# A change to a kernel

A Trainium2 kernel in raw Bass. Each change is traced through the code before it is run; then its result is given, and at the end why.

## The inputs

From the reference program:

~~~python
kernel_name = 'mk_xattn_ffn_d2_seqx_r8_ca89b7'
~~~

The reference program's inputs, by name, type and shape:

~~~text
x: float32 [64, 128, 128]
fside_BxSxS_0: float32 [64, 128, 128]
ctx_1024: float32 [64, 120, 128]
L0_xattn_Wq: float32 [128, 128]
L0_xattn_bq: float32 [128]
L0_xattn_Wk: float32 [128, 128]
L0_xattn_bk: float32 [128]
L0_xattn_Wv: float32 [128, 128]
L0_xattn_bv: float32 [128]
L0_xattn_Wp: float32 [128, 128]
L0_xattn_bp: float32 [128]
L0_ffn_wqkv: float32 [24, 128]
L0_ffn_w1: float32 [8, 704, 128]
L0_ffn_w2: float32 [8, 128, 352]
L1_xattn_W_q: float32 [128, 128]
L1_xattn_b_q: float32 [128]
L1_xattn_W_k: float32 [128, 128]
L1_xattn_b_k: float32 [128]
L1_xattn_W_v: float32 [128, 128]
L1_xattn_b_v: float32 [128]
L1_xattn_W_o: float32 [128, 128]
L1_xattn_b_o: float32 [128]
L1_ffn_Wg: float32 [8, 128]
L1_ffn_bg: float32 [8]
L1_ffn_W1: float32 [8, 64, 128]
L1_ffn_W2: float32 [8, 128, 64]
~~~

## The kernel

This version passes the check below. Parts that the changes do not touch are left out, as marked.

~~~python
import concourse.bass as bass
from concourse import mybir
from contextlib import ExitStack, contextmanager
import numpy as np
F32 = mybir.dt.float32
BF16 = mybir.dt.bfloat16
I32 = mybir.dt.int32
ACT = mybir.ActivationFunctionType
ALU = mybir.AluOpType
AX = mybir.AxisListType
B, S, D = 64, 128, 128
H, DH = 16, 8
SC = 120
E = 8
GB = 4
NG = B // GB
# ... lines 17 to 30 left out
    def sem(name):
        held.append(nc.alloc_semaphore(tag + name))
        return held[-1]
# ... lines 34 to 36 left out
class Group:
    def __init__(self, pair, par):
        self.pair, self.par = pair, par
    def __add__(self, k):
        t = self.par + k
        return Group(self.pair + t // 2 if t // 2 else self.pair, t % 2)
    @property
    def n(self):
        return self.pair * 2 + self.par
    @property
    def exists(self):
        return not isinstance(self.pair, int) or 0 <= self.n < NG
def wait(eng, sem, value):
    if isinstance(value, int) and value <= 0:
        return
    eng.wait_ge(sem, value)
def wait_apart(eng, sem, value, passed):
    if isinstance(value, int):
        return wait(eng, sem, value)
    eng.wait_ge(sem, value)
    eng.sem_inc(passed, 1)
# ... lines 58 to 60 left out
def attention_layer(nc, x_in, x_out, side_t_in, ctx_in, ctx_t_in, layer, consts, route, stacks, ys=None, expert_w=None):
    first = layer == 0
# ... lines 63 to 71 left out
    ident, ident_bf, wq, wk, wv, wo, bq, bk, bv_bc, bo_bc, half_neg = consts
    q_scr = nc.dram_tensor(tag + "q_rows", (2, 2, NPART, NPART, DH, H, 2, S), BF16, kind="Internal").ap()
    k_scr = nc.dram_tensor(tag + "k_rows", (2, 2, NPART, DH, H, 2, NK), BF16, kind="Internal").ap()
    NX = 6 if first else 7
# ... lines 76 to 124 left out
    with ExitStack() as c:
        sb = lambda name, shape, dt=F32: c.enter_context(nc.sbuf_tensor(tag + name, shape, dt))
        pb = lambda name, shape, dt=F32: c.enter_context(nc.psum_tensor(tag + name, shape, dt))
        sem = c.enter_context(phase_semaphores(nc, tag))
        two = lambda f: [f(0), f(1)]
        x_t = [sb(f"x{i}", [S, GB, D]) for i in range(NX)]
# ... lines 131 to 133 left out
        mv = sb("mv", [S, GB, 2])
        rstd = sb("rstd", [S, GB])
        xn = sb("xn", [S, GB, D])
# ... lines 137 to 154 left out
        out_t = two(lambda p: sb(f"out{p}", [S, GB, D]))
# ... lines 156 to 160 left out
        x_loaded = two(lambda p: sem(f"x_loaded{p}"))
        src_loaded = [sem(f"src_loaded{i}") for i in range(NS)]
        if first:
            ctx_loaded, ctx_T_loaded = two(lambda p: sem(f"ctx_loaded{p}")), two(lambda p: sem(f"ctx_T_loaded{p}"))
            ctx_cast = sem("ctx_cast")
        stored = two(lambda p: sem(f"stored{p}"))
        if not first:
            gathered = [two(lambda p: sem(f"gathered{p}{k}")) for k in range(TOP)]
# ... lines 169 to 172 left out
        aggregated, rstd_ready, normed = sem("aggregated"), sem("rstd_ready"), sem("normed")
        stats_ready, eps_added = sem("stats_ready"), sem("eps_added")
        misc_filled, misc_emptied = sem("misc_filled"), two(lambda p: sem(f"misc_emptied{p}"))
        q_split, k_split, v_ctx_ready = sem("q_split"), sem("k_split"), sem("v_ctx_ready")
        res_ready, split_step = sem("res_ready"), sem("split_step")
        q_cleared, first_split, steps = sem("q_cleared"), sem("first_split"), [0]
        passed = sem("passed")
        stack_filled = two(lambda p: sem(f"stack_filled{p}"))
# ... lines 181 to 194 left out
        def emptied(eng, gj, name, b=0):
            n = job_done(gj, name, b) - 1
            if n >= 0:
                eng.wait_ge(misc_emptied[n % 2], n // 2 + 1)
        if first:
            rt = Router(nc, c, route, sem, out_t, passed, emptied)
# ... lines 201 to 204 left out
        def _(sp):
            def load_x(gl):
                q = gl.par
                emptied(sp, gl + -NX, "OP")
                if not first:
                    wait(sp, gathered[0][q], gl.pair * GB * 16)
                sp.dma_start(x_t[gl.n % NX][:], x_in[gl.n]).then_inc(x_loaded[q], 16)
# ... lines 212 to 222 left out
            def load_expert_weights():
                sp.wait_ge(max_filled, NG * GB * MT_PER_B)
                sp.wait_ge(sc_filled, NG * UPS * len(CHUNKS))
                sp.dma_start(stacks.w1(), expert_w[0]).then_inc(route.w1_loaded, 16)
                sp.dma_start(stacks.w2(), expert_w[1]).then_inc(route.w2_loaded, 16)
            def zero_spare_rows():
                for k in range(E):
                    sp.dma_start(route.xs[SPARE + k * S:SPARE + (k + 1) * S], route.zeros[:]).then_inc(route.zeroed, 16)
            def zero_end_rows():
                sp.wait_ge(route.ends_ready, 1)
                for e in range(E):
                    row = sp.value_load(route.end_row[0:1, e:e + 1], min_val=e * REGION, max_val=e * REGION + TOKENS)
                    sp.dma_start(route.xs[bass.ds(row, S)], route.zeros[:]).then_inc(route.zeroed, 16)
            def step(g):
# ... lines 237 to 246 left out
                def scratch_free(gs, pr):
                    if gs.exists:
                        wait(sp, st_loaded[gs.par][pr], (gs.pair + 1) * 16 * 2 * NPART)
# ... lines 250 to 268 left out
                def store(gs):
                    emptied(sp, gs, "OP")
                    sp.dma_start(x_out[gs.n], out_t[gs.par][:]).then_inc(stored[gs.par], 16)
# ... lines 272 to 322 left out
            sp.wait_ge(stored[0], NG // 2 * 16)
            sp.wait_ge(stored[1], NG // 2 * 16)
        @block.gpsimd
        def _(pool):
# ... lines 327 to 340 left out
            def gather(g4, first_one, last_one):
                if not g4.exists:
                    return
                if first_one == 0:
                    pool.wait_ge(x_loaded[g4.par], (g4.pair + 1) * 16)
                else:
                    pool.wait_ge(gathered[0][g4.par], (g4.pair + 1) * GB * 16)
                for b, k in [(b, k) for k in range(TOP) for b in range(GB)][first_one:last_one]:
                    nc.gpsimd.indirect_dma_start(
                        out=x_t[g4.n % NX][:, b], out_offset=None, in_=ys,
                        in_offset=bass.IndirectOffsetOnAxis(ap=route.slots_all[:, g4.n, b, k:k + 1], axis=0),
                        compute_op=ALU.add).then_inc(gathered[k][g4.par], 16)
            def step(g):
# ... lines 354 to 359 stand in the diff
                        pool.wait_ge(ctx_cast, g2.n + 1)
                        split([kf[:], ctx_T[g2.par][:]], k_parts, k_split, (g2.n - 1) * 4)
                    if g3.exists:
                        wait_apart(pool, aggregated, g3.n + 1, passed)
                        nc.gpsimd.tensor_scalar(rstd[:], mv[:, :, 1], EPS, None, ALU.add).then_inc(eps_added, 1)
                        wait_apart(pool, eps_added, g3.n + 1, passed)
                        nc.gpsimd.tensor_tensor(rstd[:], rstd[:], half_neg[:], ALU.pow).then_inc(rstd_ready, 1)
                    if g1.exists:
                        wait_apart(pool, pv_done, (g1.n - 1) * UPS, passed)
                        wait_apart(pool, ctx_loaded[g1.par], (g1.pair + 1) * 16, passed)
                        nc.gpsimd.tensor_copy(
                            v_t[1][g1.par][:, :, :, 0:DH],
                            ctx_t[g1.par][:].rearrange("s b (h d) -> s b h d", d=DH)).then_inc(v_ctx_ready, 1)
                    if later:
# ... lines 374 to 395 stand in the diff
                        for b in range(GB):
# ... lines 397 to 407 stand in the diff
                        nc.gpsimd.tensor_scalar(rstd[:], mv[:, :, 1], EPS, None, ALU.add).then_inc(eps_added, 1)
                        wait(pool, eps_added, g3.n + 1)
                        nc.gpsimd.tensor_tensor(rstd[:], rstd[:], half_neg[:], ALU.pow).then_inc(rstd_ready, 1)
                    if g3.n == 0:
                        deviation()
                    if later:
                        emptied(pool, g2, "QP")
# ... lines 415 to 420 left out
                        split([kf[:]], k_parts, k_split, (g3.n - 1) * 4)
                    if g3.exists and g3.n > 0:
                        deviation()
                    gather(g + 4, GB, GB * TOP)
                    if g.exists:
                        pool.wait_ge(normed, g.n + 1)
                        r = x_t[g.n % NX]
# ... lines 428 to 435 stand in the diff
            if first:
                rt.scattering_done(pool)
        @block.scalar
        def _(act):
            def evac(g, k, job):
                _, _, name, b = job
                gj = g + job_group(*job)
                act.wait_ge(misc_filled, job_no(g, k) + 1)
                misc, bank_emptied = misc_banks[job_no(g, k) % 2], misc_emptied[job_no(g, k) % 2]
                n0 = KEYS[0]
                by_batch = lambda n: misc[:, 0:GB * n].rearrange("r (b s) -> r b s", b=GB)
# ... lines 447 to 457 left out
                elif name == "MT":
                    pr = b // 2
                    if (gj + -1).exists:
                        act.wait_ge(shift_loaded[(gj + -1).par][pr], ((gj + -1).pair + 1) * 32)
# ... lines 462 to 474 left out
            def cast_context(g2):
                act.wait_ge(ctx_T_loaded[g2.par], (g2.pair + 1) * 16)
# ... lines 477 to 513 left out
        def _(dve):
# ... lines 515 to 528 left out
            def evac(g, k, job):
# ... lines 530 to 532 left out
                misc, bank_emptied = misc_banks[job_no(g, k) % 2], misc_emptied[job_no(g, k) % 2]
                if name == "XT":
                    nc.vector.tensor_copy(xnT[:], misc[:]).then_inc(bank_emptied, 1)
                elif name == "VP":
                    n = KEYS[0]
                    wait(dve, pv_done, (gj.n - 1) * UPS)
                    nc.vector.tensor_tensor(
# ... lines 540 to 542 left out
                        ALU.add).then_inc(bank_emptied, 1)
                elif name == "OB":
# ... lines 545 to 549 left out
                    nc.vector.tensor_tensor(att[:, b], o_v[:, :, 0:DH], rden[:].unsqueeze(2).to_broadcast([S, H, DH]),
                                            ALU.mult).then_inc(bank_emptied, 1)
                elif name == "AT":
                    nc.vector.tensor_copy(attT[:], misc[:]).then_inc(bank_emptied, 1)
                elif name == "OP":
                    dve.wait_ge(res_ready, gj.n + 1)
                    wait(dve, stored[gj.par], gj.pair * 16)
                    nc.vector.tensor_tensor(out_t[gj.par][:].rearrange("s b d -> s (b d)"), misc[:],
                                            x_t[gj.n % NX][:].rearrange("s b d -> s (b d)"), ALU.add).then_inc(bank_emptied, 1)
            def statistics(g3, part):
                if part == 0:
                    if first:
                        dve.wait_ge(x_loaded[g3.par], (g3.pair + 1) * 16)
                    else:
                        dve.wait_ge(gathered[1][g3.par], (g3.pair + 1) * GB * 16)
                    wait(dve, aggregated, g3.n)
                if part < 2:
                    for b in range(2 * part, 2 * part + 2):
                        nc.vector.bn_stats(stats[:, b], x_t[g3.n % NX][:, b]).then_inc(stats_ready, 1)
                else:
                    wait_apart(dve, stats_ready, (g3.n + 1) * GB, passed)
                    if first:
                        wait(dve, normed, g3.n)
                    for b in range(GB):
                        last = nc.vector.bn_aggr(mv[:, b], stats[:, b])
                    last.then_inc(aggregated, 1)
            def normalise(g3, part):
                if part == 0:
                    dve.wait_ge(rstd_ready, g3.n + 1)
                    wait(dve, misc_filled, job_done(g3 + -1, "XT"))
                for b in range(2 * part, 2 * part + 2):
                    last = nc.vector.tensor_scalar(xn[:, b], x_t[g3.n % NX][:, b], mv[:, b, 0:1], rstd[:, b:b + 1],
                                                   ALU.subtract, ALU.mult)
                if part == 1:
                    last.then_inc(normed, 1)
            if first:
                INPUT_STAGES = {
                    (0, 3): (statistics, 0), (1, 0): (statistics, 1), (1, 1): (statistics, 2),}
            else:
                INPUT_STAGES = {(2, 0): (statistics, 0), (2, 1): (statistics, 1), (3, 0): (statistics, 2),
# ... lines 590 to 615 left out
            def split_first_group(g0):
                if first:
                    emptied(dve, g0, "KP")
                    dve.wait_ge(ctx_cast, 1)
                    split_first([kf[:], ctx_T[0][:]], k_parts, k_split)
                emptied(dve, g0, "QP")
                dve.wait_ge(k_split, 1)
                split_first([qf[:]], q_parts, q_split)
            def split_first_keys(g0):
                emptied(dve, g0, "KP")
                split_first([kf[:]], k_parts, k_split)
            def between(g, u, k):
                if (u, k) in INPUT_STAGES and (g + 3).exists:
                    stage, part = INPUT_STAGES[u, k]
                    stage(g + 3, part)
                if first and (u, k) in ROUTE_STAGES:
# ... lines 632 to 637 stand in the diff
                    clear_rest(1)
                    set_ones(1)
                if not first and g.n == -3:
                    split_first_keys(g + 3)
                if not first and g.n == -2:
                    split_first_group(g + 2)
                for u in range(UPS):
                    for what, i in UNIT:
                        if what == "job":
                            for k, j in jobs_at(g, u, i, ON_DVE):
                                evac(g, k, j)
                        elif what == "max":
                            if g1.exists:
                                row_maxima(g1, u // 2, (u % 2) * MT_PER_U + i)
                            between(g, u, i)
                    if u % 4 == 3 and g1.exists:
                        shift_parts(g1, u // 4)
                    if first and (g.n, u) == (NG, 4):
                        for k in range(TOP):
                            rt.normalise(dve, nc.vector, g + -1, k)
                if first and g.n == -2:
                    split_first_group(g + 2)
            run_steps(dve, step, LAST_STEP)
            if first:
                rt.tile_table(dve)
        @block.tensor
        def _(pe):
            mm = nc.tensor.matmul
            def fill(g, k, job):
                _, _, name, b = job
                gj = g + job_group(*job)
                n = job_no(g, k)
                misc = misc_banks[n % 2]
                wait(pe, misc_emptied[n % 2], n // 2)
                if name in ("RX", "RQ", "RC"):
                    rt.fill(pe, gj, name, misc).then_inc(misc_filled, 1)
                    return
                if name == "XT":
                    pe.wait_ge(normed, gj.n + 1)
# ... lines 677 to 705 left out
            def scores(g, u, i):
# ... lines 707 to 709 left out
                if i == 0 and hf == 0 and b % 2 == 0:
                    pe.wait_ge(shift_loaded[p][b // 2], (g.pair + 1) * 32)
# ... lines 712 to 718 left out
            def max_tile(g, b, k):
                p = g.par
                i = mx_no(g, b, k)
                if k == 0 and b % 2 == 0:
                    pe.wait_ge(st_loaded[p][b // 2], (g.pair + 1) * 16 * 2 * NPART)
# ... lines 724 to 768 left out
def constants(nc, c, w_attn, b_attn, b_rows, wqkv_t, route):
    sb = lambda name, shape, dt=F32: c.enter_context(nc.sbuf_tensor("C_" + name, shape, dt))
    ident, ident_bf, half_neg = sb("ident", [128, 128]), sb("ident_bf", [128, 128], BF16), sb("half_neg", [S, GB])
    w, bias, bias_bc = sb("w", [D, 8, D]), sb("bias", [D, 4]), sb("bias_bc", [S, 4, D])
    route.ident, route.half_neg = ident, half_neg
    route.before, route.ones, route.wT = sb("before", [128, 128], BF16), sb("ones", [128, 128], BF16), sb("wT", [D, 3 * E])
    with ExitStack() as p:
        sem = p.enter_context(phase_semaphores(nc, "C_"))
# ... lines 777 to 779 left out
        def _(sp):
            sp.dma_start(bias[:], b_attn).then_inc(bias_loaded, 16)
            sp.dma_start(w[:], w_attn).then_inc(route.consts_loaded, 16)
            sp.dma_start(bias_bc[:], b_rows.unsqueeze(0).to_broadcast([S, 4, D])).then_inc(route.consts_loaded, 16)
# ... lines 784 to 804 left out
        def _(dve):
            dve.wait_ge(made, 1)
            nc.vector.tensor_copy(ident_bf[:], ident[:])
            dve.wait_ge(bias_loaded, 16)
            for layer in range(2):
                nc.vector.tensor_scalar(bias[:, 2 * layer:2 * layer + 1], bias[:, 2 * layer:2 * layer + 1], float(DH) ** -0.5, None, ALU.mult)
    return [(ident, ident_bf, *(w[:, 4 * layer + i] for i in range(4)), bias[:, 2 * layer:2 * layer + 1],
             bias[:, 2 * layer + 1:2 * layer + 2], bias_bc[:, 2 * layer], bias_bc[:, 2 * layer + 1], half_neg) for layer in range(2)]
TOKENS = B * S
F = 352
# ... lines 815 to 820 stand in the diff
ROUTED_ROWS = SPARE + E * S
FC = (F + 127) // 128
FP = FC * 128
def loop_groups(eng, step):
    for n in range(-3, 2):
        step(Group(n // 2, n % 2))
    with eng.Fori(1, NG // 2 - 2) as pair:
        step(Group(pair, 0))
        step(Group(pair, 1))
    for n in range(NG - 4, NG + 2):
        step(Group(n // 2, n % 2))
class Router:
    def __init__(self, nc, c, route, sem, out_t, passed, emptied):
        self.nc, self.route = nc, route
        self.out_t, self.passed, self.emptied = out_t, passed, emptied
# ... lines 836 to 842 stand in the diff
        self.max, self.sum, self.weighted, self.logits = (sb(n, [S, GB, E]) for n in ("max", "sum", "weighted", "logits"))
        self.top, self.top_i = sb("top", [S, GB, 8]), sb("top_i", [S, GB, 8], mybir.dt.uint32)
        self.idx_f, self.gap, self.e2 = sb("idx_f", [S, GB, TOP]), sb("gap", [S, GB]), sb("e2", [S, GB])
        self.den, self.g0 = sb("den", [S, GB]), sb("g0", [S, GB])
        self.picked, self.picked_pos = sb("picked", [S, GB, TOP, E]), sb("picked_pos", [S, GB, TOP, E])
        self.hits = sb("hits", [S, GB, E], BF16)
        self.ranks, self.pos = sb("ranks", [S, GB + 1, E]), sb("pos", [S, GB, E])
# ... lines 850 to 859 stand in the diff
        ins.then_inc(self.order, 1)
    def after(self, dve, g, result):
        wait_apart(dve, self.order, g.n * len(self.CHAIN) + self.CHAIN.index(result) + 1, self.passed)
    def statistics(self, dve, g, part):
        if part == 0:
            self.emptied(dve, g, "OP")
            wait(dve, self.aggregated, g.n)
        if part < 2:
            for b in range(2 * part, 2 * part + 2):
# ... lines 869 to 885 stand in the diff
            q, k = self.qkv[:, :, 0:E], self.qkv[:, :, E:2 * E]
            self.emptied(dve, g, "RQ")
            self.made(v.tensor_tensor(self.products[:], q.unsqueeze(3).to_broadcast(full),
                                      k.unsqueeze(2).to_broadcast(full), ALU.mult))
        elif part == 1:
            self.after(dve, g, "products")
            self.made(v.tensor_reduce(self.max[:], self.products[:], AX.X, ALU.max))
        else:
            self.after(dve, g, "max")
            v.tensor_tensor(self.products[:], self.products[:], self.max[:].unsqueeze(3).to_broadcast(full),
                            ALU.subtract).then_inc(self.shifted, 1)
    def weigh(self, dve, g, part):
        v, full = self.nc.vector, [S, GB, E, E]
        if part == 0:
            wait_apart(dve, self.exp_ready, g.n + 1, self.passed)
# ... lines 901 to 903 left out
    def form_logits(self, dve, g, part):
# ... lines 905 to 917 left out
    def pick(self, dve, g, part):
        v, picks = self.nc.vector, [S, GB, TOP, E]
        if part == 0:
            self.after(dve, g, "top")
            v.tensor_tensor(self.gap[:], self.top[:, :, 1], self.top[:, :, 0], ALU.subtract).then_inc(self.gap_ready, 1)
# ... lines 923 to 931 left out
        else:
            self.after(dve, g, "picked")
            v.tensor_tensor(self.hits[:], self.picked[:, :, 0], self.picked[:, :, 1], ALU.add).then_inc(self.hits_ready, 1)
    def form_slots(self, dve, g, part):
        v, picks = self.nc.vector, [S, GB, TOP, E]
        if part == 0:
            wait_apart(dve, self.e2_ready, g.n + 1, self.passed)
            v.tensor_scalar(self.den[:], self.e2[:], 1.0, None, ALU.add)
            self.emptied(dve, g, "RC")
            self.made(v.tensor_tensor(self.pos[:], self.ranks[:, 0:GB],
                                      self.route.count[:].unsqueeze(1).to_broadcast([S, GB, E]), ALU.add))
        elif part == 1:
            self.after(dve, g, "pos")
            v.tensor_tensor(self.route.count[:], self.route.count[:], self.ranks[:, GB], ALU.add)
            v.reciprocal(self.g0[:], self.den[:])
            self.made(v.tensor_tensor(self.picked_pos[:], self.picked[:], self.pos[:].unsqueeze(2).to_broadcast(picks), ALU.mult))
        elif part == 2:
            self.after(dve, g, "picked_pos")
# ... lines 950 to 957 stand in the diff
        v, r = self.nc.vector, self.route
        links = [0]
        def link(ins):
            links[0] += 1
            ins.then_inc(r.table_order, 1)
            dve.wait_ge(r.table_order, links[0])
        dve.wait_ge(self.order, NG * len(self.CHAIN))
        v.tensor_copy(r.end_row[:], r.count[0:1]).then_inc(r.ends_ready, 1)
        link(v.tensor_tensor(r.nf[:], r.count[:], r.region0[:], ALU.subtract))
        link(v.tensor_scalar(r.ni[:], r.nf[:], float(S - 1), None, ALU.add))
# ... lines 968 to 970 left out
        for e in range(1, E):
            link(v.tensor_tensor(r.te[:, e:e + 1], r.te[:, e - 1:e], r.ntf[:, e:e + 1], ALU.add))
# ... lines 973 to 981 left out
    def take(self, act, g, name, misc):
        if name == "RX":
            return self.nc.scalar.copy(self.xnT[:], misc[:])
        if name == "RQ":
            return self.nc.scalar.copy(self.qkv[:].rearrange("s b e -> s (b e)"), misc[:, 0:GB * 3 * E])
        return self.nc.scalar.copy(self.ranks[:].rearrange("s b e -> s (b e)"), misc[:, 0:(GB + 1) * E])
    def exponents(self, act, g):
        act.wait_ge(self.shifted, g.n + 1)
        self.nc.scalar.activation(self.exps[:], self.products[:], ACT.Exp).then_inc(self.exp_ready, 1)
    def gap_exponent(self, act, g):
        act.wait_ge(self.gap_ready, g.n + 1)
        self.nc.scalar.activation(self.e2[:], self.gap[:], ACT.Exp).then_inc(self.e2_ready, 1)
    def fill(self, pe, g, name, misc):
        mm = self.nc.tensor.matmul
# ... lines 996 to 1002 stand in the diff
                last = mm(misc[:, b * 3 * E:(b + 1) * 3 * E], self.xnT[:, b * S:(b + 1) * S], self.route.wT[:],
                          start=True, stop=True)
        else:
            pe.wait_ge(self.hits_ready, g.n + 1)
            hits = self.hits[:].rearrange("s b e -> s (b e)")
            for b in range(GB + 1):
                for earlier in range(b):
                    last = mm(misc[:, b * E:(b + 1) * E], self.route.ones[:], hits[:, earlier * E:(earlier + 1) * E],
                              start=(earlier == 0), stop=(b == GB and earlier == b - 1))
                if b < GB:
                    last = mm(misc[:, b * E:(b + 1) * E], self.route.before[:], hits[:, b * E:(b + 1) * E],
# ... lines 1014 to 1038 stand in the diff
    (6, 3): (1, Router.form_products, 0), (7, 1): (1, Router.form_products, 1), (7, 3): (1, Router.form_products, 2),
}
class Stacks:
    def __init__(self, nc, c):
        two = lambda name, columns: [c.enter_context(nc.sbuf_tensor(f"{name}{p}", [128, columns], BF16)) for p in range(2)]
        self.q, self.k = two("stack_q", 4 * H * S), two("stack_k", 4 * H * (S + SC))
    def of_queries(self, p):
        return self.q[p][0:STACK_ROWS].rearrange("r (t h b s) -> r t h b s", t=2, h=H, b=2)
# ... lines 1047 to 1054 left out
        sb = lambda name, shape, dt=F32: c.enter_context(nc.sbuf_tensor("route_" + name, shape, dt))
        sem = c.enter_context(phase_semaphores(nc, "route_"))
        self.consts_loaded, self.w1_loaded, self.w2_loaded = sem("consts_loaded"), sem("w1_loaded"), sem("w2_loaded")
        self.zeroed, self.ends_ready, self.table_order = sem("zeroed"), sem("ends_ready"), sem("table_order")
        self.xs = xs
# ... lines 1060 to 1070 left out
def expert_tiles(nc, ys, route, stacks):
    xs, tile_row, tile_expert = route.xs, route.tile_row, route.tile_expert
    with ExitStack() as c:
        sb = lambda name, shape, dt=F32: c.enter_context(nc.sbuf_tensor("M_" + name, shape, dt))
        pb = lambda name, shape, dt=F32: c.enter_context(nc.psum_tensor("M_" + name, shape, dt))
        sem = c.enter_context(phase_semaphores(nc, "M_"))
        two = lambda f: [f(0), f(1)]
        ident = route.ident
        W1, W2 = 2 * FP, FC * D
        w1_all, w2_all = stacks.w1(), stacks.w2()
        NX, NY, NW, PIECES = 6, 4, 3, 16
        w1 = [sb(f"w1_{i}", [D, W1]) for i in range(NW)]
        w2 = [sb(f"w2_{i}", [128, W2]) for i in range(NW)]
        x_t = [sb(f"x{i}", [S, ROW]) for i in range(NX)]
# ... lines 1085 to 1091 left out
        order = sem("order")
        x_loaded = [sem(f"x_loaded{i}") for i in range(NX)]
# ... lines 1094 to 1107 left out
        def _(sp):
            sp.wait_ge(route.zeroed, 2 * E * 16)
            def step(t):
                tl = t + 3
                if has(tl):
                    wait(sp, y_ready, tl - NX + 1)
                    r = row_of(sp, tl)
                    sp.dma_start(x_t[tl % NX][:], xs[bass.ds(r, S)]).then_inc(x_loaded[tl % NX], 16)
            run(step)
        @block.gpsimd
        def _(pool):
            pool.wait_ge(route.w2_loaded, 16)
            def step(t):
                tw, ts = t + 2, t - 1
                if has(tw):
                    e_w = expert_of(pool, tw)
                    wait(pool, y_done, tw - NW + 1)
                    nc.gpsimd.tensor_copy(w2[tw % NW][:], w2_all[:, bass.ds(e_w * W2, W2)]).then_inc(w2_ready, 1)
# ... lines 1126 to 1132 left out
        def _(pe):
            def step(t):
                tx, th, ty = t + 2, t + 1, t
                if has(tx):
                    p = tx % 2
                    pe.wait_ge(x_loaded[tx % NX], (tx // NX + 1) * 16)
                    wait(pe, xT_ready, tx - 1)
                    nc.tensor.transpose(ps_x[p][:, 0:S], x_t[tx % NX][:, 0:D], ident[:]).then_inc(x_turned, 1)
# ... lines 1141 to 1161 left out
        def _(act):
            act.wait_ge(route.w1_loaded, 16)
            def step(t):
                tw, th = t + 3, t + 1
                if has(tw):
                    e_w = expert_of(act, tw)
                    wait(act, g_done, tw - NW + 1)
                    nc.scalar.copy(w1[tw % NW][:], w1_all[:, bass.ds(e_w * W1, W1)]).then_inc(w1_ready, 1)
# ... lines 1170 to 1176 left out
        def _(dve):
# ... lines 1178 to 1180 left out
            def link(ins):
                links[0] += 1
                ins.then_inc(order, 1)
                dve.wait_ge(order, links[0])
# ... lines 1185 to 1195 left out
            def step(t):
# ... lines 1197 to 1202 left out
                if has(th):
# ... lines 1204 to 1207 left out
                    nc.vector.tensor_tensor(hT[p][:], act_a[p][:], ps_g[p][:, 0:FC * S], ALU.mult).then_inc(hT_ready, 1)
                if 0 <= t - PIECES < PIECES:
                    prepare_stacks(t - PIECES)
                if has(ty):
# ... lines 1212 to 1214 left out
                    nc.vector.tensor_scalar(y_t[ty % NY][:], ps_y[p][:, 0:D], x_t[ty % NX][:, D:D + 1], None,
                                            ALU.mult).then_inc(y_ready, 1)
            run(step)
R = 64
ER = E * R
SCALING = 2.0
def adapter_layer(nc, x_v, o_v, wg_t, bg, W1_t, W2_t):
    with ExitStack() as c:
        sb = lambda name, shape, dt=F32: c.enter_context(nc.sbuf_tensor("F_" + name, shape, dt))
        pb = lambda name, shape, dt=F32: c.enter_context(nc.psum_tensor("F_" + name, shape, dt))
        sem = c.enter_context(phase_semaphores(nc, "F_"))
        two = lambda f: [f(0), f(1)]
        ident, half_neg, euler = sb("ident", [128, 128]), sb("half_neg", [S, GB]), sb("euler", [S, GB])
# ... lines 1228 to 1230 left out
        x_t = two(lambda p: sb(f"x{p}", [S, GB, D]))
        res_t = two(lambda p: sb(f"res{p}", [S, GB, D]))
        stats, mv, rstd, xn = sb("stats", [S, GB, 6]), sb("mv", [S, GB, 2]), sb("rstd", [S, GB]), sb("xn", [S, GB, D])
# ... lines 1234 to 1236 left out
        diff, e2, den, gates = sb("diff", [S, GB]), sb("e2", [S, GB]), sb("den", [S, GB]), sb("gates", [S, GB, TOP])
# ... lines 1238 to 1241 left out
        out_t = two(lambda p: sb(f"out{p}", [S, GB, D]))
# ... lines 1243 to 1245 left out
        passed, order = sem("passed"), sem("order")
        x_loaded, res_loaded, stored = (two(lambda p: sem(f"{n}{p}")) for n in ("x_loaded", "res_loaded", "stored"))
# ... lines 1248 to 1257 left out
        def _(sp):
            def load_weights():
                sp.dma_start(wgT[:], wg_t).then_inc(loaded, 16)
                sp.dma_start(bg_bc[:], bg.unsqueeze(0).to_broadcast([S, E])).then_inc(loaded, 16)
                sp.dma_start(w1T[:], W1_t).then_inc(loaded, 16)
                sp.dma_start(w2T[:], W2_t).then_inc(loaded, 16)
            def step(g):
                g3, gm = g + 3, g + -1
                if g3.exists:
                    wait_apart(sp, normed, g3.n - 1, passed)
                    sp.dma_start(x_t[g3.par][:], x_v[g3.n]).then_inc(x_loaded[g3.par], 16)
# ... lines 1269 to 1273 left out
                if gm.exists:
                    wait_apart(sp, summed, (gm.n + 1) * GB, passed)
                    sp.dma_start(o_v[gm.n], out_t[gm.par][:]).then_inc(stored[gm.par], 16)
            loop_groups(sp, step)
            for p in range(2):
                sp.wait_ge(stored[p], NG // 2 * 16)
        @block.gpsimd
        def _(pool):
            nc.gpsimd.memset(half_neg[:], -0.5).then_inc(cleared, 1)
            pool.wait_ge(cleared, 1)
            nc.gpsimd.memset(ident[:], 0.0).then_inc(cleared, 1)
# ... lines 1285 to 1292 left out
            def step(g):
                g1, g2 = g + 1, g + 2
                if g2.exists:
                    wait_apart(pool, aggregated, g2.n + 1, passed)
                    nc.gpsimd.tensor_scalar(rstd[:], mv[:, :, 1], EPS, None, ALU.add).then_inc(eps_added, 1)
                    wait_apart(pool, eps_added, g2.n + 1, passed)
                    nc.gpsimd.tensor_tensor(rstd[:], rstd[:], half_neg[:], ALU.pow).then_inc(rstd_ready, 1)
                if g1.exists:
                    wait_apart(pool, gap_ready, g1.n + 1, passed)
                    nc.gpsimd.tensor_tensor(e2[:], euler[:], diff[:], ALU.pow).then_inc(e2_ready, 1)
            loop_groups(pool, step)
        @block.tensor
        def _(pe):
            pe.wait_ge(made, 1)
            def step(g):
                g1 = g + 1
                for b in range(GB):
                    if b == 0 and g1.exists:
                        pe.wait_ge(normed, g1.n + 1)
# ... lines 1312 to 1315 left out
                    if b == 1 and g1.exists:
# ... lines 1317 to 1319 left out
                        wait(pe, gap_ready, g1.n)
# ... lines 1321 to 1366 left out
        def _(dve):
            v_ = nc.vector
            dve.wait_ge(made, 2)
            def step(g):
                g1, g2 = g + 1, g + 2
                links = [0]
                def link(ins):
                    links[0] += 1
                    ins.then_inc(order, 1)
                    wait_apart(dve, order, g1.n * ORDER + links[0], passed)
                for b in range(GB):
                    if b == 0 and g2.exists:
                        wait_apart(dve, x_loaded[g2.par], (g2.pair + 1) * 16, passed)
                        for j in range(GB):
                            v_.bn_stats(stats[:, j], x_t[g2.par][:, j]).then_inc(stats_ready, 1)
                        wait_apart(dve, stats_ready, (g2.n + 1) * GB, passed)
                        for j in range(GB):
                            last = v_.bn_aggr(mv[:, j], stats[:, j])
                        last.then_inc(aggregated, 1)
                    if b == 3 and g2.exists:
                        wait_apart(dve, rstd_ready, g2.n + 1, passed)
# ... lines 1388 to 1391 left out
                        last.then_inc(normed, 1)
                    if b == 1 and g1.exists:
# ... lines 1394 to 1401 left out
                        v_.tensor_tensor(diff[:], top[:, :, 1], top[:, :, 0], ALU.subtract).then_inc(gap_ready, 1)
# ... lines 1403 to 1430 left out
def encoder(nc, a, out):
    x1, x3 = (nc.dram_tensor(n, (NG, S, GB, D), F32, kind="Internal").ap() for n in ("x1", "x3"))
    xs = nc.dram_tensor("routed_in", (ROUTED_ROWS, ROW), F32, kind="Internal").ap()
    ys = nc.dram_tensor("routed_out", (TILES * S, D), F32, kind="Internal").ap()
    with ExitStack() as c:
        route, stacks = Route(nc, c, xs), Stacks(nc, c)
# ... lines 1437 to 1478 left out
~~~

## The check

Each version is built for the chip and then run in the instruction-level simulator with its race detector on. The run must end, and the outputs must be finite and agree with the reference within bounds. A version can fail by a data race, a semaphore race, a deadlock, NaN or inf, wrong values, a read of memory that it has not written, or a refusal by the build. The simulator fills memory that was never written with NaN and refuses most reads of bytes that still belong to an earlier tile.

## Change 1, to the kernel above

~~~diff
--- before.py
+++ after.py
@@ -354,6 +354,8 @@
                 g1, g2, g3 = g + 1, g + 2, g + 3
                 later = g2.exists and g2.n > 0
                 if first:
+                    if (g + -4).exists:
+                        rt.scatter(pool, g + -4, 1)
                     if later:
                         wait_apart(pool, q_split, g2.n, passed)
                         emptied(pool, g2, "KP")
@@ -374,22 +376,12 @@
                         emptied(pool, g2, "QP")
                         wait_apart(pool, k_split, g2.n + (1 if KP_FIRST else 0), passed)
                         split([qf[:]], q_parts, q_split, (g2.n - 1) * 4 + (2 if KP_FIRST else 0))
-                    late = g.n < NG
+                    if (g + -1).exists:
+                        rt.deviation(pool, g + -1)
+                        if g.n < NG:
+                            rt.normalise(pool, nc.gpsimd, g + -1, 0)
                     if g.n <= NG and (g + -3).exists:
                         rt.scatter(pool, g + -3, 0)
-                    if g.n == NG:
-                        rt.scatter(pool, g + -3, 1)
-                    if g.exists:
-                        pool.wait_ge(normed, g.n + 1)
-                        r = x_t[g.n % NX]
-                        nc.gpsimd.tensor_tensor(r[:], r[:], bo_bc[:].unsqueeze(1).to_broadcast([S, GB, D]),
-                                                ALU.add).then_inc(res_ready, 1)
-                    if (g + -1).exists:
-                        rt.deviation(pool, g + -1)
-                    if (g + -1).exists and late:
-                        rt.normalise(pool, nc.gpsimd, g + -1, 0)
-                    if late and (g + -3).exists:
-                        rt.scatter(pool, g + -3, 1)
                     if g3.exists:
                         pool.wait_ge(rstd_ready, g3.n + 1)
                         wait(pool, misc_filled, job_done(g2, "XT"))
@@ -397,11 +389,17 @@
                             last = nc.gpsimd.tensor_scalar(xn[:, b], x_t[g3.n % NX][:, b], mv[:, b, 0:1], rstd[:, b:b + 1],
                                                            ALU.subtract, ALU.mult)
                         last.then_inc(normed, 1)
-                    if (g + -2).exists and g.n >= NG:
+                    if g.exists:
+                        pool.wait_ge(normed, g.n + 1)
+                        r = x_t[g.n % NX]
+                        nc.gpsimd.tensor_tensor(r[:], r[:], bo_bc[:].unsqueeze(1).to_broadcast([S, GB, D]),
+                                                ALU.add).then_inc(res_ready, 1)
+                    if g.n == NG:
+                        rt.scatter(pool, g + -2, 0)
+                    if g.n == NG + 1:
+                        rt.scatter(pool, g + -3, 1)
                         for k in range(TOP):
                             rt.scatter(pool, g + -2, k)
-                    if (g + -1).exists and late:
-                        rt.normalise(pool, nc.gpsimd, g + -1, 1)
                 else:
                     def deviation():
                         wait(pool, aggregated, g3.n + 1)
@@ -428,8 +426,8 @@
                         nc.gpsimd.tensor_tensor(r[:], r[:], bo_bc[:].unsqueeze(1).to_broadcast([S, GB, D]),
                                                 ALU.add).then_inc(res_ready, 1)
             if first:
-                for p in range(2):
-                    nc.gpsimd.memset(rt.xn[p][:, :, :, D:ROW], 0.0)
+                for rows in rt.xn:
+                    nc.gpsimd.memset(rows[:, :, D:ROW], 0.0)
                 fill_rest(0)
                 pool.wait_ge(route.consts_loaded, 48)
             run_steps(pool, step, LAST_STEP)
@@ -632,6 +630,8 @@
                     behind, stage, part = ROUTE_STAGES[u, k]
                     if (g + -behind).exists:
                         stage(rt, dve, g + -behind, part)
+                if first and (g.n, u, k) == (NG + 1, 2, 1):
+                    rt.regate(dve, g + -3, 0)
             def step(g):
                 g1 = g + 1
                 if first and g.n == -1:
@@ -815,6 +815,8 @@
 TOP = 2
 REGION = TOKENS + S
 ROW = D + 4
+RING = 3
+GATE_COLUMNS = 1
 TILES = TOKENS * TOP // S + E - 1
 TILE_COLUMNS = (TILES + S - 1) // S
 SPARE = E * REGION
@@ -836,7 +838,8 @@
         sb = lambda name, shape, dt=F32: c.enter_context(nc.sbuf_tensor("R_" + name, shape, dt))
         two = lambda f: [f(0), f(1)]
         self.stats, self.mv, self.rstd = sb("stats", [S, GB, 6]), sb("mv", [S, GB, 2]), sb("rstd", [S, GB])
-        self.xn = two(lambda p: sb(f"xn{p}", [S, TOP, GB, ROW]))
+        self.xn = [sb(f"xn{i}", [S, GB, ROW]) for i in range(RING)]
+        self.second = two(lambda p: sb(f"second{p}", [S, GB, 1]))
         self.xnT, self.qkv = sb("xnT", [D, GB * S]), sb("qkv", [S, GB, 3 * E])
         self.products = sb("products", [S, GB, E, E])
         self.exps = sb("exps", [S, GB, E, E])
@@ -850,10 +853,15 @@
         self.slot_f = sb("slot_f", [S, GB, TOP])
         self.slot = two(lambda p: sb(f"slot{p}", [S, GB, TOP], mybir.dt.uint32))
         (self.stats_ready, self.aggregated, self.eps_added, self.rstd_ready, self.normed, self.shifted, self.exp_ready,
-         self.gap_ready, self.e2_ready, self.hits_ready, self.slot_ready, self.order, self.copied) = (sem("R_" + n) for n in (
-             "stats_ready", "aggregated", "eps_added", "rstd_ready", "normed", "shifted", "exp_ready", "gap_ready",
-             "e2_ready", "hits_ready", "slot_ready", "order", "copied"))
-        self.scattered = two(lambda p: two(lambda k: sem(f"R_scattered{p}{k}")))
+         self.gap_ready, self.e2_ready, self.hits_ready, self.slot_ready, self.order, self.copied, self.regated) = (
+             sem("R_" + n) for n in (
+                 "stats_ready", "aggregated", "eps_added", "rstd_ready", "normed", "shifted", "exp_ready", "gap_ready",
+                 "e2_ready", "hits_ready", "slot_ready", "order", "copied", "regated"))
+        self.scattered = [two(lambda k: sem(f"R_scattered{i}{k}")) for i in range(RING)]
+    def rows(self, g, k):
+        return (g.n + 1) % RING if k and g.n == NG - 1 else g.n % RING
+    def scatters_of(self, i, k, before):
+        return sum(self.rows(Group(n // 2, n % 2), k) == i for n in range(before)) * GB * 16
     CHAIN = ("products", "max", "weighted", "reciprocals", "logits", "top", "top_index", "index", "picked",
              "pos", "picked_pos", "slots")
     def made(self, ins):
@@ -869,17 +877,22 @@
                 self.nc.vector.bn_stats(self.stats[:, b], self.out_t[g.par][:, b]).then_inc(self.stats_ready, 1)
         else:
             wait_apart(dve, self.stats_ready, (g.n + 1) * GB, self.passed)
-            wait(dve, self.copied, g.n)
+            wait(dve, self.normed, g.n)
             for b in range(GB):
                 last = self.nc.vector.bn_aggr(self.mv[:, b], self.stats[:, b])
             last.then_inc(self.aggregated, 1)
     def normalise(self, eng, vec, g, k):
         eng.wait_ge(self.rstd_ready, g.n + 1)
-        wait(eng, self.scattered[g.par][k], g.pair * GB * 16)
+        i = self.rows(g, k)
+        wait(eng, self.scattered[i][1], self.scatters_of(i, 1, g.n))
         for b in range(GB):
-            last = vec.tensor_scalar(self.xn[g.par][:, k, b, 0:D], self.out_t[g.par][:, b], self.mv[:, b, 0:1],
+            last = vec.tensor_scalar(self.xn[i][:, b, 0:D], self.out_t[g.par][:, b], self.mv[:, b, 0:1],
                                      self.rstd[:, b:b + 1], ALU.subtract, ALU.mult)
         last.then_inc(self.copied if k else self.normed, 1)
+    def regate(self, dve, g, part):
+        i = self.rows(g, 0)
+        dve.wait_ge(self.scattered[i][0], self.scatters_of(i, 0, g.n + 1))
+        self.nc.vector.tensor_copy(self.xn[i][:, :, D:D + GATE_COLUMNS], self.second[g.par][:]).then_inc(self.regated, 1)
     def form_products(self, dve, g, part):
         v, full = self.nc.vector, [S, GB, E, E]
         if part == 0:
@@ -950,8 +963,9 @@
             self.made(v.tensor_reduce(self.slot_f[:], self.picked_pos[:], AX.X, ALU.add))
         else:
             self.after(dve, g, "slots")
-            v.tensor_copy(self.xn[g.par][:, 0, :, D], self.g0[:])
-            v.tensor_tensor(self.xn[g.par][:, 1, :, D], self.e2[:], self.g0[:], ALU.mult)
+            second = self.xn[self.rows(g, 1)][:, :, D:D + GATE_COLUMNS] if g.n == NG - 1 else self.second[g.par][:]
+            v.tensor_copy(self.xn[self.rows(g, 0)][:, :, D], self.g0[:])
+            v.tensor_tensor(second[:, :, 0], self.e2[:], self.g0[:], ALU.mult)
             v.tensor_copy(self.slot[g.par][:], self.slot_f[:]).then_inc(self.slot_ready, 1)
             v.tensor_copy(self.route.slots_f[:, bass.ds(g.n * (GB * TOP), GB * TOP)], self.slot_f[:].rearrange("s b k -> s (b k)"))
     def tile_table(self, dve):
@@ -996,7 +1010,7 @@
         if name == "RX":
             pe.wait_ge(self.normed, g.n + 1)
             for b in range(GB):
-                last = self.nc.tensor.transpose(misc[:, b * S:(b + 1) * S], self.xn[g.par][:, 0, b, 0:D], self.route.ident[:])
+                last = self.nc.tensor.transpose(misc[:, b * S:(b + 1) * S], self.xn[self.rows(g, 0)][:, b, 0:D], self.route.ident[:])
         elif name == "RQ":
             self.emptied(pe, g, "RX")
             for b in range(GB):
@@ -1014,25 +1028,30 @@
                               start=(b == 0), stop=True)
         return last
     def deviation(self, pool, g):
-        wait(pool, self.copied, g.n)
+        wait(pool, self.normed, g.n)
         wait_apart(pool, self.aggregated, g.n + 1, self.passed)
         self.nc.gpsimd.tensor_scalar(self.rstd[:], self.mv[:, :, 1], EPS, None, ALU.add).then_inc(self.eps_added, 1)
         wait_apart(pool, self.eps_added, g.n + 1, self.passed)
         self.nc.gpsimd.tensor_tensor(self.rstd[:], self.rstd[:], self.route.half_neg[:], ALU.pow).then_inc(self.rstd_ready, 1)
     def scatter(self, pool, g, k):
         pool.wait_ge(self.slot_ready, g.n + 1)
-        pool.wait_ge(self.copied, g.n + 1)
+        pool.wait_ge(self.normed, g.n + 1)
+        if k and g.n == NG - 1:
+            pool.wait_ge(self.copied, 1)
+        elif k:
+            pool.wait_ge(self.regated, g.n + 1)
+        i = self.rows(g, k)
         for b in range(GB):
             self.nc.gpsimd.indirect_dma_start(
                 out=self.route.xs, out_offset=bass.IndirectOffsetOnAxis(ap=self.slot[g.par][:, b, k:k + 1], axis=0),
-                in_=self.xn[g.par][:, k, b], in_offset=None).then_inc(self.scattered[g.par][k], 16)
+                in_=self.xn[i][:, b], in_offset=None).then_inc(self.scattered[i][k], 16)
     def scattering_done(self, pool):
-        for p in range(2):
+        for i in range(RING):
             for k in range(TOP):
-                pool.wait_ge(self.scattered[p][k], NG // 2 * GB * 16)
+                pool.wait_ge(self.scattered[i][k], self.scatters_of(i, k, NG))
 ROUTE_STAGES = {
     (0, 1): (2, Router.weigh, 0), (0, 3): (2, Router.weigh, 1), (1, 0): (2, Router.form_logits, 0),
-    (1, 2): (2, Router.form_logits, 1), (2, 0): (2, Router.form_logits, 2), (2, 2): (2, Router.pick, 0),
+    (1, 1): (4, Router.regate, 0), (1, 2): (2, Router.form_logits, 1), (2, 0): (2, Router.form_logits, 2), (2, 2): (2, Router.pick, 0),
     (2, 3): (2, Router.pick, 1), (3, 0): (2, Router.pick, 2), (3, 1): (1, Router.statistics, 0),
     (3, 2): (1, Router.statistics, 1), (3, 3): (1, Router.statistics, 2), (4, 0): (2, Router.form_slots, 0),
     (4, 2): (2, Router.form_slots, 1), (5, 0): (2, Router.form_slots, 2), (5, 1): (2, Router.form_slots, 3),
~~~

### Trace

1. The diff, hunk by hunk.
 - Pool step, top: new `rt.scatter(pool, g + -4, 1)` before the splits. Touches slot, xn, regated.
 - Pool step, middle: deviation and `normalise(…, 0)` move up; the second normalise on pool goes; scatter k=0 stays at g-3; res moves below the xn normalise; tail scatters at NG and NG+1.
 - Pool start: memset of columns D:ROW over three buffers.
 - DVE `between`: extra `regate(g + -3)` at (NG+1, 2, 1).
 - Constants: RING = 3, GATE_COLUMNS = 1.
 - Router buffers: `xn` three of [S, GB, ROW], new `second` two of [S, GB, 1].
 - Semaphores: new `regated`, `scattered` three by two, helpers `rows` and `scatters_of`.
 - Router statistics, normalise, new regate: waits on normed instead of copied; wait on `scattered[i][1]`.
 - form_slots, fill RX, deviation, scatter, scattering_done, ROUTE_STAGES: new indices, (1, 1) with behind 4.

2. Are the indices Python integers? `x_t[g.n % NX]` indexes a list in the same step, and `g.n == NG` is a Python test, so this layer is unrolled. NG = 64 // 4 = 16. `Group(8, 1) + -4`: t = -3, t // 2 = -2, pair 6, par 1, n = 13. The arithmetic holds for negative offsets.

3. Space and legality. Old xn: 2 × 2 × 4 × 132 × 4 = 8448 bytes per partition. New: 3 × 4 × 132 × 4 = 6336, plus 32 for `second`. It shrinks. `regate` copies fp32 [S, 4, 1] to [S, 4, 1] in SBUF on VectorE, which is legal. The memset covers the pad columns of all three buffers, and columns 0:D are written by normalise before each scatter, so every row that leaves is written.

4. Pool schedule per step n. scatter(n-4, 1) runs for n = 4..17, groups 0..13. scatter(n-3, 0) runs for n = 3..16, groups 0..13. n = 16 adds (14, 0). n = 17 adds (14, 1), (15, 0), (15, 1). Every pair is scattered once. Normalise k=0 on pool runs for n = 1..15, groups 0..14; group 15 is left to the printed DVE block `if first and (g.n, u) == (NG, 4)`, which does both k.

5. Regate schedule. (1, 1) with behind 4 handles groups 0..13 at steps 4..17; (17, 2, 1) handles group 14. The count `regated >= g.n + 1` is then met in group order. Group 15 does not regate: it uses a separate buffer and `copied`, which is incremented once by `normalise(…, 1)`.

6. First trips: can pool step 4 stall for ever? scatter(0, 1) waits regated >= 1. DVE gives that at step 4 (1, 1), after `scattered[0][0] >= 64`, from scatter(0, 0) in pool step 3. That scatter waits slot_ready >= 1, given at DVE step 2 (5, 1). Before (1, 1) in step 4, DVE also runs attention statistics for group 7, which waits normed >= 7, from pool step 3. Among the printed waits none needs pool to be past its new first line; the job table and the PE schedule are left out.

7. Slot reuse in the middle, group 6, slot 0. Pool step 7 first issues scatter(3, 1), then normalise(6, 0) waits `scattered[0][1]` at scatters_of(0, 1, 6), groups 0 and 3, 128. Both are issued by then. The k=0 scatter of group 3 is complete too, because regate(3) waited for it before giving the regated count that pool took. Data columns are safe. The gate column of group 6 is written by DVE at step 8, after products of group 6, which lie behind the PE transpose that waits router normed, itself after the 128. That closes with `pe.wait_ge(self.normed, g.n + 1)`.

8. `second[par]`: written for group m at DVE step m+2 (5, 1), read by regate(m) at step m+4 (1, 1), overwritten for m+2 at step m+4 (5, 1). The Trainium skill's VectorE page says a same-engine read-after-write is not made safe by the DRAIN. Here regate waits on `scattered[i][0]`, whose DMA waited slot_ready, attached to a later VectorE instruction than the write; VectorE is strict FIFO. The value is in place.

9. `mv` and `rstd` with copied replaced by normed. Statistics part 2 of group n-1 waits router normed >= n-1, so group n-2 has been read by its one normalise. out_t of group n-2 is overwritten by the OP evacuation of group n in step n+1, after DVE took that same count in step n. For group 15 both normalises are on DVE, and no later group writes mv or rstd.

10. The last trip: where do the rows of group 15 go? rows(15, 0) = 15 % 3 = 0. rows(15, 1) = 16 % 3 = 1. Slot 1 also belongs to groups 1, 4, 7, 10, 13. DVE at step 16, after unit 4, runs normalise(15, 0) first: scatters_of(0, 1, 15) counts groups 0, 3, 6, 9, 12, giving 5 × 64 = 320. scatter(12, 1) is at the top of pool step 16, after regate(12) at DVE step 16 (1, 1), which is before unit 4. That wait passes. rstd_ready >= 16 comes from deviation(15) in pool step 16, whose aggregated >= 16 comes from DVE (3, 3). That also passes.

11. Then normalise(15, 1): `wait(eng, self.scattered[i][1], self.scatters_of(i, 1, g.n))` with i = 1. range(15) holds n % 3 == 1 for 1, 4, 7, 10, 13, again 320. Is scatter(13, 1) issued by then? Its only call is at the top of pool step 17 (`g + -4`). It waits `self.regated` >= 14.

12. Who gives the fourteenth regated? regate(13) comes from ROUTE_STAGES (1, 1), behind 4, at DVE step 17. The extra call at (17, 2, 1) is group 14. DVE is still in step 16 waiting for 320 while `scattered[1][1]` holds 4 × 64 = 256. Pool waits for DVE's step 17, and DVE waits for pool's scatter of step 17. Could another increment reach `scattered[1][1]`? Only scatter(15, 1) also maps there, issued later in pool step 17. Nothing breaks the cycle.

13. Remaining places. scattering_done totals: k=0 slots 0, 1, 2 have 6, 5, 5 groups; k=1 has 5, 6, 5, consistent with the calls but never reached. Three more semaphores are allocated; the total in use is in left-out lines.

14. Weighing. The ring traffic of groups 0..14 shows no unordered access in the printed lines. The tail has a cycle between VectorE and pool that holds on every schedule: normalise(15, 1) in step 16 needs the second scatter of group 13, which needs a regate that VectorE performs only in step 17. The forecast is a hang near the end of the first layer.

Verdict before the run: it deadlocks (chance of passing: 3 in 100).

### Result

The version failed with a data race.

~~~text
RaceCondition: Single-core race (core 0)
WRITE(R_slot0) without proper synchronization with prior op READ(R_slot0) that updates L0_R_scattered01 to 16, but this WRITE only waited on L0_R_scattered01 >= 0.
Prior Instruction I-1094 :  PL DMACopy out=[dt.float32@routed_in_set:[[132, 67584], [1, 132]]] in=[dt.float32@R_xn0_set:[[528, 128], [1, 132]], dt.uint32@R_slot0_set+1:[[8, 128], [1, 1]], R[Pool_last_index_1092]] queue=qPoolDynamic mode=Copy oob_is_err=True cce_op=AluOpType.bypass single_packet=False ant_dge_precooked=False  update:S[L0_R_scattered01]+=16
Current Instruction I-4815 : DVE TensorCopy out=[dt.uint32@R_slot0_set:[[8, 128], [1, 8]]] in=[dt.float32@R_slot_f_set:[[8, 128], [1, 8]]]  update:S[L0_R_slot_ready]++1
~~~

## Trying a fix

The message names the DVE copy into R_slot0 in form_slots, for group 2 at step 4 (5, 1). The earlier reader, scatter(0, 1), updates scattered01 to 16. The write relied only on scattered01 >= 0. The new first pool line issues that scatter in step 4, while normalise(2, 0) now waits for ring slot 2 and no longer for group 0. The slot lists still alternate by par. They need the ring of xn: group n then reuses the list of n - 3, whose first scatter regate awaited and whose second normalise(n, 0) awaited. A DVE wait would also serve, but would tie step 4 to pool progress. Trace steps 10 to 12 also hold a deadlock; normalise(15, 1) must follow regate(13) and precede the gate write at step 17 (5, 1).

~~~diff
--- before.py
+++ after.py
@@ -654,6 +654,7 @@
                         shift_parts(g1, u // 4)
                     if first and (g.n, u) == (NG, 4):
-                        for k in range(TOP):
-                            rt.normalise(dve, nc.vector, g + -1, k)
+                        rt.normalise(dve, nc.vector, g + -1, 0)
+                    if first and (g.n, u) == (NG + 1, 2):
+                        rt.normalise(dve, nc.vector, g + -2, 1)
                 if first and g.n == -2:
                     split_first_group(g + 2)
@@ -852,5 +853,5 @@
         self.ranks, self.pos = sb("ranks", [S, GB + 1, E]), sb("pos", [S, GB, E])
         self.slot_f = sb("slot_f", [S, GB, TOP])
-        self.slot = two(lambda p: sb(f"slot{p}", [S, GB, TOP], mybir.dt.uint32))
+        self.slot = [sb(f"slot{i}", [S, GB, TOP], mybir.dt.uint32) for i in range(RING)]
         (self.stats_ready, self.aggregated, self.eps_added, self.rstd_ready, self.normed, self.shifted, self.exp_ready,
          self.gap_ready, self.e2_ready, self.hits_ready, self.slot_ready, self.order, self.copied, self.regated) = (
@@ -967,5 +968,5 @@
             v.tensor_copy(self.xn[self.rows(g, 0)][:, :, D], self.g0[:])
             v.tensor_tensor(second[:, :, 0], self.e2[:], self.g0[:], ALU.mult)
-            v.tensor_copy(self.slot[g.par][:], self.slot_f[:]).then_inc(self.slot_ready, 1)
+            v.tensor_copy(self.slot[g.n % RING][:], self.slot_f[:]).then_inc(self.slot_ready, 1)
             v.tensor_copy(self.route.slots_f[:, bass.ds(g.n * (GB * TOP), GB * TOP)], self.slot_f[:].rearrange("s b k -> s (b k)"))
     def tile_table(self, dve):
@@ -1044,5 +1045,5 @@
         for b in range(GB):
             self.nc.gpsimd.indirect_dma_start(
-                out=self.route.xs, out_offset=bass.IndirectOffsetOnAxis(ap=self.slot[g.par][:, b, k:k + 1], axis=0),
+                out=self.route.xs, out_offset=bass.IndirectOffsetOnAxis(ap=self.slot[g.n % RING][:, b, k:k + 1], axis=0),
                 in_=self.xn[i][:, b], in_offset=None).then_inc(self.scattered[i][k], 16)
     def scattering_done(self, pool):
~~~

Group 3 is the first to reuse a slot list, behind normalise(3, 0) and regate(0). Group 15 reuses list 0 after DVE awaited both scatters of group 12. At step 17 after unit 2, scatter(13, 1) can be issued, and mv, rstd and out_t of group 15 have no later writer. One more list costs 32 bytes per partition, less than the change freed. The semaphore total and left-out readers remain a risk, but a pass is likely. Chance of passing: 83 in 100.

The patched version passed the check.

The pass confirms that the patched version orders every access to `slot` in the simulator and reaches its end; it was not run on a chip. It cures the race and keeps the ring and the delayed second scatter. It gives up 32 bytes per partition and moves normalise(15, 1) to step 17, a hunk that no run tested alone. On "`normalise(2, 0)` now waits for ring slot 2": the lost wait on the second scatter was in normalise(2, 1).

## Why change 1 failed

The deciding rule is that a reader's completion must reach the next writer through waits when that writer is on another engine; pool's order of issue does not supply that to VectorE. It comes from the message, and the Trainium skill's architecture page calls unsynchronised access by independent engines a real hazard.

Before the change, statistics(3) took copied >= 3 in DVE step 4 at (3, 3), ahead of the write at (5, 1). normalise(2, 1) gave that count only after it had waited for `scattered[0][1]` >= 64. The change replaced copied by normed there.

The second fault is the cycle of steps 10 to 12. An engine must not wait for a count whose giver needs a later instruction of that same engine.

On a chip a delayed pool could send group 0's rows to group 2's slots (not run).

The trace in hindsight. No step visited `slot`, though step 1 listed it. Step 8 examined the neighbouring two-deep tile `second[par]`, whose reader and writer share VectorE, and stopped there. Step 14 then claimed "no unordered access in the printed lines" for the ring traffic of groups 0 to 14, although those scatters also read `slot`. Its forecast and the verdict named a deadlock, but the run stopped at a data race first.

Step 9 followed the swap of copied for normed only for `mv`, `rstd` and `out_t`. Step 4 had scatter(0, 1) in pool step 4, and the (5, 1) entry put group 2's write in DVE step 4, so the collision could be read from the printed lines.

The cycle of steps 10 to 12 recounts correctly: 320 needed, 256 present, regate(13) only in step 17. It lies behind the race, and no run showed it. In the patched version normalise(15, 1) runs in step 17 after unit 2, behind regate(13) at (1, 1) and before the gate write at (5, 1), so the cycle is gone.

To carry over. When a change delays a reader or weakens a wait such as copied to normed, list every buffer that reader takes, index tiles of an indirect DMA included, and find, for each one, the waits by which the next writer of the same bytes learns that the reader is done. A deeper buffer helps where such waits already cover the older reader; an added wait can serve as well.
